# Redistribution of the transposed-probability copies between the vector and scalar engines, and a new place for the tensor engine's transposes within each head step

A Trainium2 kernel in raw Bass, reviewed for correctness before it was run.

## The reference

~~~python
import numpy as np
import jax
import jax.numpy as jnp
def _softmax(x, axis=-1):
    return jax.nn.softmax(x, axis=axis)
def _gelu(x):
    return jax.nn.gelu(x, approximate=True)
def _silu(x):
    return jax.nn.silu(x)
def _sigmoid(x):
    return jax.nn.sigmoid(x)
def _layernorm(x, axis=-1, eps=1e-05):
    m = jnp.mean(x, axis=axis, keepdims=True)
    v = jnp.var(x, axis=axis, keepdims=True)
    return (x - m) / jnp.sqrt(v + eps)
def _scatter_add(tgt, idx, src, axis=0):
    return tgt.at[idx].add(src)
def _segment_sum(src, seg, n):
    return jax.ops.segment_sum(src, seg, n)
kernel_name = 'mk_decoder_preln_d1_seqx_r8_259a26'
def setup_inputs(seed: int=0):
    np.random.seed(seed)
    _w = jnp.asarray
    def _rec_inputs():
        import jax
        import jax.numpy as jnp
        _rk = jax.random.key(seed)
        x = 7.22e-05 + 1 * jax.random.normal(jax.random.fold_in(_rk, 1), (32, 64, 256), jnp.float32)
        _lenS = 64 - jax.random.randint(jax.random.fold_in(_rk, 7), (32,), 0, max(1, 64 // 4) + 1, jnp.int32)
        _lenS2 = 64 - jax.random.randint(jax.random.fold_in(_rk, 8), (32,), 0, max(1, 64 // 4) + 1, jnp.int32)
        _ctx_2048P = jax.random.normal(jax.random.fold_in(_rk, 11), (32, 16, 256), jnp.float32)
        _ctx_2048c = jax.random.dirichlet(jax.random.fold_in(_rk, 511), 0.3 * jnp.ones((16,), jnp.float32), (32, 64))
        _ctx_2048t = jnp.einsum('bsk,bkd->bsd', _ctx_2048c, _ctx_2048P)
        _ctx_2048t = _ctx_2048t * jax.lax.rsqrt(jnp.mean(jnp.square(_ctx_2048t)) + 1e-12) * 0.953939
        ctx_2048 = -0.000514642 + 1.00011 * (_ctx_2048t + 0.3 * jax.random.normal(jax.random.fold_in(_rk, 611), (32, 64, 256), jnp.float32))
        return (x, ctx_2048)
    x, ctx_2048 = _rec_inputs()
    def _L0_attn_setup():
        import jax, jax.numpy as jnp
        import numpy as np
        D_MODEL = 256
        NUM_HEADS = 16
        NUM_GROUPS = 4
        HEAD_DIM = D_MODEL // NUM_HEADS
        ROPE_THETA = 10000.0
        def apply_rope(x):
            B, S, H, Dh = x.shape
            inv_freq = 1.0 / ROPE_THETA ** (jnp.arange(0, Dh, 2, dtype=jnp.float32) / Dh)
            pos = jnp.arange(S, dtype=jnp.float32)
            ang = pos[:, None] * inv_freq[None, :]
            cos = jnp.cos(ang)[None, :, None, :]
            sin = jnp.sin(ang)[None, :, None, :]
            x1 = x[..., 0::2]
            x2 = x[..., 1::2]
            r1 = x1 * cos - x2 * sin
            r2 = x1 * sin + x2 * cos
            return jnp.stack([r1, r2], axis=-1).reshape(B, S, H, Dh)
        key = jax.random.key(seed)
        kx, kq, kk, kv, ko = jax.random.split(key, 5)
        B, S = (4, 512)
        x = jax.random.normal(kx, (B, S, D_MODEL), dtype=jnp.float32)
        init = 0.02
        Wq = jax.random.normal(kq, (D_MODEL, D_MODEL), dtype=jnp.float32) * init
        Wk = jax.random.normal(kk, (D_MODEL, D_MODEL), dtype=jnp.float32) * init
        Wv = jax.random.normal(kv, (D_MODEL, D_MODEL), dtype=jnp.float32) * init
        Wo = jax.random.normal(ko, (D_MODEL, D_MODEL), dtype=jnp.float32) * init
        return {'x': x, 'Wq': Wq, 'Wk': Wk, 'Wv': Wv, 'Wo': Wo}
    _L0_attn_all = _L0_attn_setup()
    _L0_attn_in = {k: v for k, v in _L0_attn_all.items() if k in ('Wq', 'Wk', 'Wv', 'Wo')}
    del _L0_attn_all
    def _L0_xattn_setup():
        import jax, jax.numpy as jnp
        import numpy as np
        D_MODEL = 256
        NUM_HEADS = 16
        HEAD_DIM = D_MODEL // NUM_HEADS
        def _fq_sym(x, axis):
            s = jnp.max(jnp.abs(x), axis=axis, keepdims=True) / 127.0
            s = jnp.maximum(s, 1e-08)
            q = jnp.clip(jnp.round(x / s), -127.0, 127.0) * s
            return x + jax.lax.stop_gradient(q - x)
        def _fq_unsigned(x, axis):
            s = jnp.max(x, axis=axis, keepdims=True) / 255.0
            s = jnp.maximum(s, 1e-08)
            q = jnp.clip(jnp.round(x / s), 0.0, 255.0) * s
            return x + jax.lax.stop_gradient(q - x)
        key = jax.random.key(seed)
        ks = jax.random.split(key, 8)
        B, N, M, C = (2, 256, 64, D_MODEL)
        return {'x': jax.random.normal(ks[0], (B, N, C), jnp.float32), 'cond': jax.random.normal(ks[1], (B, M, C), jnp.float32), 'Wq': jax.random.normal(ks[2], (C, C), jnp.float32) * 0.02, 'bq': jnp.zeros((C,), jnp.float32), 'Wkv': jax.random.normal(ks[3], (C, 2 * C), jnp.float32) * 0.02, 'bkv': jnp.zeros((2 * C,), jnp.float32), 'Wp': jax.random.normal(ks[4], (C, C), jnp.float32) * 0.02, 'bp': jnp.zeros((C,), jnp.float32)}
    _L0_xattn_all = _L0_xattn_setup()
    _L0_xattn_in = {k: v for k, v in _L0_xattn_all.items() if k in ('Wq', 'bq', 'Wkv', 'bkv', 'Wp', 'bp')}
    del _L0_xattn_all
    def _L0_ffn_setup():
        import jax, jax.numpy as jnp
        import numpy as np
        NUM_EXPERTS = 8
        TOP_K = 2
        ROUTE_SCALE = 1.0
        DIM = 256
        HIDDEN = 128
        BATCH, SEQ = (4, 64)
        def _moe(x, gate, expert_bias, w1, w2, w3, shared_w1, shared_w2, shared_w3):
            bs, slen, dim = x.shape
            xt = x.reshape(-1, dim)
            scores = jax.nn.sigmoid((xt @ gate.T).astype(jnp.float32))
            _, sel = jax.lax.top_k(scores + expert_bias[None, :], TOP_K)
            top_scores = jnp.take_along_axis(scores, sel, axis=1) * ROUTE_SCALE
            flat_sel = sel.reshape(-1)
            order = jnp.argsort(flat_sel, stable=True)
            scores_sorted = top_scores.reshape(-1)[order]
            token_idx = order // TOP_K
            expert_ids = flat_sel[order]
            routed = xt[token_idx]
            routed = (routed.astype(jnp.float32) * scores_sorted[:, None]).astype(x.dtype)
            xb = routed.astype(jnp.bfloat16)
            out_r = jnp.zeros_like(routed)
            for e in range(NUM_EXPERTS):
                w1e = w1[e].astype(jnp.bfloat16)
                w2e = w2[e].astype(jnp.bfloat16)
                w3e = w3[e].astype(jnp.bfloat16)
                h = jax.nn.silu(xb @ w1e.T) * (xb @ w3e.T)
                oe = (h @ w2e.T).astype(routed.dtype)
                out_r = out_r + jnp.where((expert_ids == e)[:, None], oe, 0.0)
            hs = jax.nn.silu(xt @ shared_w1.T) * (xt @ shared_w3.T)
            out = hs @ shared_w2.T
            out = out.at[token_idx].add(out_r)
            return out.reshape(bs, slen, dim)
        key = jax.random.key(seed)
        ks = jax.random.split(key, 9)
        s = 0.02
        return {'x': jax.random.normal(ks[0], (BATCH, SEQ, DIM), jnp.float32), 'gate': jax.random.normal(ks[1], (NUM_EXPERTS, DIM), jnp.float32) * s, 'expert_bias': jnp.zeros((NUM_EXPERTS,), jnp.float32), 'w1': jax.random.normal(ks[2], (NUM_EXPERTS, HIDDEN, DIM), jnp.float32) * s, 'w2': jax.random.normal(ks[3], (NUM_EXPERTS, DIM, HIDDEN), jnp.float32) * s, 'w3': jax.random.normal(ks[4], (NUM_EXPERTS, HIDDEN, DIM), jnp.float32) * s, 'shared_w1': jax.random.normal(ks[5], (HIDDEN, DIM), jnp.float32) * s, 'shared_w2': jax.random.normal(ks[6], (DIM, HIDDEN), jnp.float32) * s, 'shared_w3': jax.random.normal(ks[7], (HIDDEN, DIM), jnp.float32) * s}
    _L0_ffn_all = _L0_ffn_setup()
    _L0_ffn_in = {k: v for k, v in _L0_ffn_all.items() if k in ('gate', 'expert_bias', 'w1', 'w2', 'w3', 'shared_w1', 'shared_w2', 'shared_w3')}
    del _L0_ffn_all
    return {'x': x, 'ctx_2048': ctx_2048, 'L0_attn_Wq': _L0_attn_in['Wq'], 'L0_attn_Wk': _L0_attn_in['Wk'], 'L0_attn_Wv': _L0_attn_in['Wv'], 'L0_attn_Wo': _L0_attn_in['Wo'], 'L0_xattn_Wq': _L0_xattn_in['Wq'], 'L0_xattn_bq': _L0_xattn_in['bq'], 'L0_xattn_Wkv': _L0_xattn_in['Wkv'], 'L0_xattn_bkv': _L0_xattn_in['bkv'], 'L0_xattn_Wp': _L0_xattn_in['Wp'], 'L0_xattn_bp': _L0_xattn_in['bp'], 'L0_ffn_gate': _L0_ffn_in['gate'], 'L0_ffn_expert_bias': _L0_ffn_in['expert_bias'], 'L0_ffn_w1': _L0_ffn_in['w1'], 'L0_ffn_w2': _L0_ffn_in['w2'], 'L0_ffn_w3': _L0_ffn_in['w3'], 'L0_ffn_shared_w1': _L0_ffn_in['shared_w1'], 'L0_ffn_shared_w2': _L0_ffn_in['shared_w2'], 'L0_ffn_shared_w3': _L0_ffn_in['shared_w3']}
def reference(x, ctx_2048, L0_attn_Wq, L0_attn_Wk, L0_attn_Wv, L0_attn_Wo, L0_xattn_Wq, L0_xattn_bq, L0_xattn_Wkv, L0_xattn_bkv, L0_xattn_Wp, L0_xattn_bp, L0_ffn_gate, L0_ffn_expert_bias, L0_ffn_w1, L0_ffn_w2, L0_ffn_w3, L0_ffn_shared_w1, L0_ffn_shared_w2, L0_ffn_shared_w3):
    import jax
    import jax.numpy as jnp
    def _L0_attn_ref(x, Wq, Wk, Wv, Wo):
        import jax, jax.numpy as jnp
        import numpy as np
        D_MODEL = 256
        NUM_HEADS = 16
        NUM_GROUPS = 4
        HEAD_DIM = D_MODEL // NUM_HEADS
        ROPE_THETA = 10000.0
        def apply_rope(x):
            B, S, H, Dh = x.shape
            inv_freq = 1.0 / ROPE_THETA ** (jnp.arange(0, Dh, 2, dtype=jnp.float32) / Dh)
            pos = jnp.arange(S, dtype=jnp.float32)
            ang = pos[:, None] * inv_freq[None, :]
            cos = jnp.cos(ang)[None, :, None, :]
            sin = jnp.sin(ang)[None, :, None, :]
            x1 = x[..., 0::2]
            x2 = x[..., 1::2]
            r1 = x1 * cos - x2 * sin
            r2 = x1 * sin + x2 * cos
            return jnp.stack([r1, r2], axis=-1).reshape(B, S, H, Dh)
        B, S, _ = x.shape
        H, G, Dh = (NUM_HEADS, NUM_GROUPS, HEAD_DIM)
        q = (x @ Wq.T).reshape(B, S, H, Dh)
        k = (x @ Wk.T).reshape(B, S, H, Dh)
        v = (x @ Wv.T).reshape(B, S, H, Dh)
        q = apply_rope(q)
        k = apply_rope(k)
        q = q.reshape(B, S, G, H // G, Dh).transpose(0, 1, 3, 2, 4).reshape(B, S, H, Dh)
        scores = jnp.einsum('bshd,bstd->bsht', q, k) / jnp.sqrt(jnp.asarray(Dh, x.dtype))
        probs = jax.nn.softmax(scores, axis=-1)
        attn = jnp.einsum('bsht,bstd->bshd', probs, v).reshape(B, S, H * Dh)
        return attn @ Wo.T
    def _L0_xattn_ref(x, cond, Wq, bq, Wkv, bkv, Wp, bp):
        import jax, jax.numpy as jnp
        import numpy as np
        D_MODEL = 256
        NUM_HEADS = 16
        HEAD_DIM = D_MODEL // NUM_HEADS
        def _fq_sym(x, axis):
            s = jnp.max(jnp.abs(x), axis=axis, keepdims=True) / 127.0
            s = jnp.maximum(s, 1e-08)
            q = jnp.clip(jnp.round(x / s), -127.0, 127.0) * s
            return x + jax.lax.stop_gradient(q - x)
        def _fq_unsigned(x, axis):
            s = jnp.max(x, axis=axis, keepdims=True) / 255.0
            s = jnp.maximum(s, 1e-08)
            q = jnp.clip(jnp.round(x / s), 0.0, 255.0) * s
            return x + jax.lax.stop_gradient(q - x)
        B, N, C = x.shape
        H, hd = (NUM_HEADS, HEAD_DIM)
        q = (x @ Wq + bq).reshape(1, B * N, H, hd)
        kv = (cond @ Wkv + bkv).reshape(1, -1, 2, H, hd)
        k, v = (kv[:, :, 0], kv[:, :, 1])
        scale = 1.0 / np.sqrt(hd).astype(np.float32)
        q = jnp.transpose(q * scale, (0, 2, 1, 3))
        k = jnp.transpose(k, (0, 2, 1, 3))
        v = jnp.transpose(v, (0, 2, 1, 3))
        q = _fq_sym(q, axis=-1)
        k = _fq_sym(k, axis=-1)
        v = _fq_sym(v, axis=2)
        attn = jnp.einsum('bhqd,bhkd->bhqk', q, k)
        attn = jax.nn.softmax(attn.astype(jnp.float32), axis=-1)
        attn = _fq_unsigned(attn, axis=-1)
        out = jnp.einsum('bhqk,bhkd->bhqd', attn, v)
        out = jnp.transpose(out, (0, 2, 1, 3)).reshape(B, N, C)
        return out @ Wp + bp
    def _L0_ffn_ref(x, gate, expert_bias, w1, w2, w3, shared_w1, shared_w2, shared_w3):
        import jax, jax.numpy as jnp
        import numpy as np
        NUM_EXPERTS = 8
        TOP_K = 2
        ROUTE_SCALE = 1.0
        DIM = 256
        HIDDEN = 128
        BATCH, SEQ = (4, 64)
        def _moe(x, gate, expert_bias, w1, w2, w3, shared_w1, shared_w2, shared_w3):
            bs, slen, dim = x.shape
            xt = x.reshape(-1, dim)
            scores = jax.nn.sigmoid((xt @ gate.T).astype(jnp.float32))
            _, sel = jax.lax.top_k(scores + expert_bias[None, :], TOP_K)
            top_scores = jnp.take_along_axis(scores, sel, axis=1) * ROUTE_SCALE
            flat_sel = sel.reshape(-1)
            order = jnp.argsort(flat_sel, stable=True)
            scores_sorted = top_scores.reshape(-1)[order]
            token_idx = order // TOP_K
            expert_ids = flat_sel[order]
            routed = xt[token_idx]
            routed = (routed.astype(jnp.float32) * scores_sorted[:, None]).astype(x.dtype)
            xb = routed.astype(jnp.bfloat16)
            out_r = jnp.zeros_like(routed)
            for e in range(NUM_EXPERTS):
                w1e = w1[e].astype(jnp.bfloat16)
                w2e = w2[e].astype(jnp.bfloat16)
                w3e = w3[e].astype(jnp.bfloat16)
                h = jax.nn.silu(xb @ w1e.T) * (xb @ w3e.T)
                oe = (h @ w2e.T).astype(routed.dtype)
                out_r = out_r + jnp.where((expert_ids == e)[:, None], oe, 0.0)
            hs = jax.nn.silu(xt @ shared_w1.T) * (xt @ shared_w3.T)
            out = hs @ shared_w2.T
            out = out.at[token_idx].add(out_r)
            return out.reshape(bs, slen, dim)
        return _moe(x, gate, expert_bias, w1, w2, w3, shared_w1, shared_w2, shared_w3)
    x = x + _L0_attn_ref(_layernorm(x, axis=-1), L0_attn_Wq, L0_attn_Wk, L0_attn_Wv, L0_attn_Wo)
    x = x + _L0_xattn_ref(_layernorm(x, axis=-1), ctx_2048, L0_xattn_Wq, L0_xattn_bq, L0_xattn_Wkv, L0_xattn_bkv, L0_xattn_Wp, L0_xattn_bp)
    x = x + _L0_ffn_ref(_layernorm(x, axis=-1), L0_ffn_gate, L0_ffn_expert_bias, L0_ffn_w1, L0_ffn_w2, L0_ffn_w3, L0_ffn_shared_w1, L0_ffn_shared_w2, L0_ffn_shared_w3)
    return x
_drawn_inputs = setup_inputs
def setup_inputs(seed=0):
    import zlib
    import numpy as np
    out = dict(_drawn_inputs(seed))
    spreads = {'L0_xattn_bq': (0.0, 0.8),
     'L0_xattn_bkv': (0.0, 0.1),
     'L0_xattn_bp': (0.0, 0.1),
     'L0_ffn_expert_bias': (0.0, 0.8)}
    factors = {'ctx_2048': 5.791,
     'L0_attn_Wq': 8.0,
     'L0_attn_Wk': 8.0,
     'L0_xattn_Wq': 8.0,
     'L0_xattn_Wkv': 6.607,
     'L0_ffn_gate': 8.0,
     'L0_ffn_w1': 8.0,
     'L0_ffn_w2': 8.0,
     'L0_ffn_w3': 8.0,
     'L0_ffn_shared_w1': 4.875,
     'L0_ffn_shared_w2': 4.819,
     'L0_ffn_shared_w3': 4.799}
    for name, (base, spread) in spreads.items():
        noise = np.random.default_rng([zlib.crc32(name.encode()), seed]).standard_normal(out[name].shape)
        drawn = base * np.exp(spread * noise) if base else spread * noise
        out[name] = jnp.asarray(drawn.astype(out[name].dtype))
    for name, factor in factors.items():
        out[name] = (out[name] * factor).astype(out[name].dtype)
    return out
~~~

## The kernel before

This version passed the check below.

Parts that the change does not touch are left out, as marked.

~~~python
from contextlib import ExitStack
import numpy as np
import concourse.bass as bass
from concourse import mybir
F32 = mybir.dt.float32
BF16 = mybir.dt.bfloat16
F16 = mybir.dt.float16
U16 = mybir.dt.uint16
I32 = mybir.dt.int32
ALU = mybir.AluOpType
ACT = mybir.ActivationFunctionType
AX = mybir.AxisListType
P = 128
D = 256
C = D // P
H = 16
HD = D // H
G = 4
E = 8
EG = 4
F = 128
NTOK = 32 * 64
T = NTOK // P
SEQ = 64
KEYS = 512
HALF = NTOK // 2
RING = 4
LAG = 4
TURN = 2
DVE_KEEPS = (11, 12, 13, 14)
EPS = 1e-5
FOLDED = (1, 2, 5, 6, 9, 10, 13, 14)
LN255 = float(np.log(255.0))
MAGIC = 1.5 * 2.0 ** 23
FLOOR = 1e-8
MARK = 3e38
UNIT = 2.0 ** -24
class Tile:
    def __init__(self, idx):
        self.idx, self.par = idx, idx % 2
    def __add__(self, n):
        return Tile(self.idx + n)
    def starts(self):
        return self.idx == 0
    def exists(self):
        return 0 <= self.idx < T
    def count(self, n, extra=0):
        return self.idx * n + extra
    def due(self, n, extra=0):
        return self.idx * n + extra if self.idx * n + extra > 0 else None
    def pairs(self, n, extra=0):
        return self.idx // 2 * n + extra
def over_tiles(body):
    for t in range(T + 2):
        body(Tile(t))
def layer_kernel(nc, a):
    with ExitStack() as ctx:
        def sb(name, shape, dt=F32):
            return ctx.enter_context(nc.sbuf_tensor(name, shape, dt))
        def sem(name):
            return ctx.enter_context(nc.semaphore(name))
        ident = sb("ident", [P, P])
        ident_bf = sb("ident_bf", [P, P], BF16)
        ident_f16 = sb("ident_f16", [P, P], F16)
        rope_cos = sb("rope_cos", [P, HD])
        rope_sin = sb("rope_sin", [P, HD])
        ones_row = sb("ones_row", [1, P])
        minus_half = sb("minus_half", [P, 1])
        minus_one = sb("minus_one", [P, 1])
        earlier = sb("earlier", [P, E, E])
        w_qkv = sb("w_qkv", [P, C, 3 * D])
        w_o = sb("w_o", [P, C, D])
        w_xq = sb("w_xq", [P, C, D])
        b_xq = sb("b_xq", [1, D])
        early = sb("early", [P, 4 * D])
        w_kv = early[:].rearrange("p (c n) -> p c n", c=C)
        b_k = sb("b_k", [1, D])
        b_v = sb("b_v", [P, C])
        w_p = sb("w_p", [P, C, D])
        b_p = sb("b_p", [1, D])
        w_gate = sb("w_gate", [P, C, E])
        b_expert = sb("b_expert", [P, E])
        w_s1 = sb("w_s1", [P, C, F])
        w_s3 = sb("w_s3", [P, C, F])
        w_s2 = sb("w_s2", [F, D])
        w_1 = sb("w_1", [P, E, C, F], BF16)
        w_3 = sb("w_3", [P, E, C, F], BF16)
        w_2 = sb("w_2", [F, E, D], BF16)
        v_max = sb("v_max", [P, C])
        v_scale = sb("v_scale", [P, C])
        v_inv = sb("v_inv", [P, C])
        k_scale = sb("k_scale", [P, 2 * H])
        k_inv = sb("k_inv", [P, 2 * H])
        keys = sb("keys", [P, H // 2, NTOK], BF16)
        values = sb("values", [P, T, H // 2, 3, HD], F16)
        def beside_zeros(buf, i, h):
            j = h // G % 2
            return buf[:, i, G * (h // (2 * G)) + h % G, j:j + 2, :].rearrange("p a d -> p (a d)")
        score = sb("score", [P, RING, NTOK])
        low = sb("low", [P, RING, 2])
        exp_bias = sb("exp_bias", [P, RING])
        prob = sb("prob", [P, RING, NTOK], F16)
        prob_t = sb("prob_t", [P, RING, T, P], F16)
        assert RING == 4
        cond_t = score[:, 0:2, :]
# ... lines 106 to 167 left out
        ps_score = ctx.enter_context(nc.psum_tensor("ps_score", [P, 2, 2, KEYS], F32))
        ps_pv = ctx.enter_context(nc.psum_tensor("ps_pv", [P, 512], F32))
        bank = {n: ctx.enter_context(nc.psum_tensor(f"ps_{n}", [P, 512], F32)) for n in (5, 6, 7)}
# ... lines 171 to 546 left out
        def _(act):
# ... lines 548 to 637 left out
            def exp_head(h, t):
# ... lines 639 to 647 left out
                act.activation(prob[:, s, :].bitcast(U16), score[:, s, :], ACT.Exp,
                               bias=exp_bias[:, s:s + 1], scale=-1.0,
                               accum_out=prob_sum[:, t.par, h:h + 1]).then_inc(prob_ready, 1)
            def keep_turned(h, t):
                act.wait_ge(turn_made, t.count(H, h + 1))
                if t.starts() and h == 0:
# ... lines 654 to 658 left out
                act.copy(prob_t[:, h % RING].rearrange("p k q -> p (k q)").bitcast(I32),
                         ps_score[:, slot(h + TURN, 2)].rearrange("p b k -> p (b k)").bitcast(I32)
                         ).then_inc(turn_kept, 1)
            def keep_xo(t):
# ... lines 663 to 673 left out
                if (due := t.due(1)) is not None:
                    act.wait_ge(out_done, due)
                act.copy(x_two[:], bank[6][:, 0:D]).then_inc(two_done, 1)
            def gate_exponentials(t):
                act.wait_ge(gate_made, t.count(1, 1))
                if (due := t.due(13, -11)) is not None:
                    act.wait_ge(gate_chain, due)
                act.activation(gate_exp[:], bank[5][:, 0:E], ACT.Exp, scale=-1.0).then_inc(gate_exped, 1)
            def shared_tanhs(t):
                act.wait_ge(shared_made, t.count(1, 1))
                if (due := t.due(2)) is not None:
                    act.wait_ge(shared_chain, due)
                act.activation(shared_tanh[:], bank[7][:, 0:P], ACT.Tanh, scale=0.5).then_inc(shared_tanhed, 1)
            def keep_gates(i, t):
                act.wait_ge(gate_spread, t.count(2, i + 1))
                if (due := t.due(2)) is not None:
                    act.wait_ge(routed_kept, due)
                act.copy(gate_wide[:, EG * i:EG * i + EG, :].rearrange("p e q -> p (e q)"), bank[6 + i][:, :]
                         ).then_inc(gate_kept, 1)
            def hidden_tanh(i, t):
                act.wait_ge(hidden_made, t.count(4, 2 * i + 1))
                if (due := t.due(4, 2 * i)) is not None:
                    act.wait_ge(hidden_chain, due)
                act.activation(tanh[:].rearrange("p e q -> p (e q)"), bank[(5, 7)[i]][:, :], ACT.Tanh, scale=0.5
                               ).then_inc(hidden_tanhed, 1)
            def body(t):
                a, n, m, o = t + 2, t + 1, t + -1, t + -2
                late = 2 if t.starts() else 0
                behind = late // 2
                for h in range(H):
                    if o.exists() and h == 1:
                        hidden_tanh(1, o)
                    if m.exists() and h == 15:
                        hidden_tanh(0, m)
                    if t.starts() and h == 2:
                        head_exp(n)
                    if a.exists():
                        if h == 1 + behind:
                            ln_apply(0, x_in[:, a.par, :], a)
                        if h == 2 + behind:
                            ln_keep(0, a)
                        if h == 4 + behind:
                            keep_qkv(0, a)
                        if h == 7:
                            keep_qkv(1, a)
                    if m.exists() and h == 2:
                        keep_xo(m)
                    if m.exists() and h == 6:
                        keep_two(m)
                    if n.exists() and h == 7 + late:
                        keep_ho(n)
                    if n.exists() and h == 8 + late:
                        keep_one(n)
                    if m.exists():
                        if h == 8:
                            ln_apply(2, x_two[:], m)
                        if h == 9:
                            ln_keep(2, m)
                        if h == 10:
                            gate_exponentials(m)
                    if n.exists():
                        if h == 10 + late:
                            ln_apply(1, x_one[:, n.par, :], n)
                        if h == 11 + late:
                            ln_keep(1, n)
                    if m.exists() and h == 12:
                        shared_tanhs(m)
                    if n.exists() and h == 13 + late:
                        keep_queries(n)
                    if m.exists() and t.exists() and h in (13, 14):
                        keep_gates(h - 13, m)
                    if a.exists() and h == 14:
                        head_exp(a)
                    if h >= TURN and t.exists() and h not in DVE_KEEPS:
                        keep_turned(h - TURN, t)
                    if h < TURN and m.exists():
                        keep_turned(H + h - TURN, m)
                    if t.exists():
                        exp_head(h, t)
            first, second = Tile(0), Tile(1)
            ln_apply(0, x_in[:, 0, :], first)
            ln_keep(0, first)
            keep_qkv(0, first)
            keep_qkv(1, first)
            act.wait_ge(kv_loaded, 16 * 3)
            for u in range(T // 2 + 2):
                if u == 5:
                    ln_apply(0, x_in[:, 1, :], second)
                    head_exp(first)
                if u == 6:
                    ln_keep(0, second)
                if u == 7:
                    keep_qkv(0, second)
                    keep_qkv(1, second)
                if u == 9:
                    keep_ho(first)
                keys_and_values(u)
            keep_one(first)
            ln_apply(1, x_one[:, 0, :], first)
            ln_keep(1, first)
            keep_values(0)
            keep_values(1)
            keep_queries(first)
            keep_values(2)
            keep_values(3)
            over_tiles(body)
        @block.vector
        def _(dve):
            def quantise_keys(u):
                kp = key_bank(u).rearrange("p (h d) -> p h d", d=HD)
                dve.wait_ge(k_product, u + 1)
                step = Tile(u)
                dve.tensor_reduce(k_max, kp, AX.X, ALU.max, apply_absolute_value=True
                    ).then_inc(k_chain, 1)
                dve.wait_ge(k_chain, step.count(6, 1))
                dve.tensor_scalar(k_scale[:], k_max, 1.0 / 127.0, FLOOR, ALU.mult, ALU.max
                    ).then_inc(k_chain, 1)
                dve.wait_ge(k_chain, step.count(6, 2))
                dve.reciprocal(k_inv[:], k_scale[:]).then_inc(k_chain, 1)
                dve.wait_ge(k_chain, step.count(6, 3))
                dve.tensor_tensor(kp, kp, over(k_inv[:], HD), ALU.mult).then_inc(k_chain, 1)
                dve.wait_ge(k_chain, step.count(6, 4))
                dve.tensor_scalar(key_bank(u), key_bank(u), MAGIC, MAGIC, ALU.add, ALU.subtract
                    ).then_inc(k_chain, 1)
                dve.wait_ge(k_chain, step.count(6, 5))
                dve.tensor_tensor(kp, kp, over(k_scale[:], HD), ALU.mult).then_inc(k_chain, 1)
                dve.wait_ge(k_chain, step.count(6, 6))
            def rest_of_keys(u):
                r = u % 2
                kp = key_bank(u).rearrange("p (h d) -> p h d", d=HD)
                dve.wait_ge(k_high, u + 1)
                dve.tensor_tensor(kp, kp, k_parts[:, r, :, :, 0, :].rearrange("p a h d -> p (a h) d"),
                                  ALU.subtract).then_inc(k_rested, 1)
            def low_part_of_keys(u):
                r = u % 2
                kp = key_bank(u).rearrange("p (h d) -> p h d", d=HD)
                dve.wait_ge(k_mid, u + 1)
                dve.tensor_tensor(k_parts[:, r, :, :, 2, :].rearrange("p a h d -> p (a h) d"), kp,
                                  k_parts[:, r, :, :, 1, :].rearrange("p a h d -> p (a h) d"),
                                  ALU.subtract).then_inc(k_split, 1)
            def keys_step(u):
                if u >= 2:
                    low_part_of_keys(u - 2)
                if u < T // 2:
                    quantise_keys(u)
                if 1 <= u <= T // 2:
                    rest_of_keys(u - 1)
            def value_maxima(c):
                dve.wait_ge(vt_kept, T // 4 * (c + 1))
                dve.tensor_reduce(v_max[:, c:c + 1], v_t[:, c, :], AX.X, ALU.max, apply_absolute_value=True
                                  ).then_inc(v_chain, 1)
# ... lines 825 to 914 left out
            def bias(h, t):
# ... lines 916 to 919 left out
                dve.tensor_scalar(exp_bias[:, s:s + 1], low[:, s, 0:1], low[:, s, 1:2], LN255, ALU.min, ALU.add
                                  ).then_inc(bias_ready, 1)
            def keep_turned(h, t):
                dve.wait_ge(turn_made, t.count(H, h + 1))
                if (due := t.due(H, h - RING + 1)) is not None:
                    dve.wait_ge(pv_done, due)
                dve.tensor_copy(prob_t[:, h % RING].rearrange("p k q -> p (k q)").bitcast(I32),
                                ps_score[:, slot(h + TURN, 2)].rearrange("p b k -> p (b k)").bitcast(I32)
                                ).then_inc(turn_kept, 1)
            def cross_sum(t):
# ... lines 930 to 946 left out
                dve.wait_ge(last_chain, 2)
                dve.scalar_tensor_tensor(out=biased, in0=sig, scalar=1.0, in1=b_expert[:], op0=ALU.mult, op1=ALU.add
                                         ).then_inc(last_chain, 1)
                dve.wait_ge(last_chain, 3)
                dve.max(best, biased).then_inc(last_chain, 1)
                dve.wait_ge(last_chain, 4)
                dve.memset(best[:, 2:8], -MARK).then_inc(last_chain, 1)
                dve.wait_ge(last_chain, 5)
                dve.match_replace(marked, best, biased, MARK).then_inc(last_chain, 1)
                dve.wait_ge(last_chain, 6)
                dve.wait_ge(gate_spread, t.count(2))
                dve.scalar_tensor_tensor(out=routed_gate[:], in0=marked, scalar=MARK, in1=sig, op0=ALU.is_equal,
                                         op1=ALU.mult).then_inc(last_chain, 1)
            def route_last(i, t):
                dve.wait_ge(gate_spread, t.count(2, i + 1))
                dve.wait_ge(ln_kept[2], t.count(1, 1))
                dve.wait_ge(hidden_made, t.count(4))
                dve.tensor_tensor(routed_t[:, EG * i:EG * i + EG], normed_t[:, 2].unsqueeze(1).to_broadcast([P, EG, C, P]),
                                  bank[6 + i][:, :].rearrange("p (e q) -> p e q", e=EG).unsqueeze(2).to_broadcast([P, EG, C, P]),
                                  ALU.mult).then_inc(routed_kept, 1)
            def silu_mul(t, chain, n, at, out, th, first_, second):
                dve.scalar_tensor_tensor(out=th, in0=th, scalar=1.0, in1=first_, op0=ALU.add, op1=ALU.mult
                                         ).then_inc(chain, 1)
                dve.wait_ge(chain, t.count(n, at + 1))
                dve.scalar_tensor_tensor(out=out, in0=th, scalar=0.5, in1=second, op0=ALU.mult, op1=ALU.mult
                                         ).then_inc(chain, 1)
            def shared_hidden(t):
                dve.wait_ge(shared_tanhed, t.count(1, 1))
                if (due := t.due(1)) is not None:
                    dve.wait_ge(moe_made, due)
                silu_mul(t, shared_chain, 2, 0, shared_h[:], shared_tanh[:], bank[7][:, 0:P],
                         bank[7][:, P:2 * P])
            def expert_hidden(i, t):
                dve.wait_ge(hidden_tanhed, t.count(2, i + 1))
                dve.wait_ge(hidden_made, t.count(4, 2 * i + 2))
                if (due := t.due(1)) is not None:
                    dve.wait_ge(moe_made, due)
                if (due := t.due(4, 2 * i)) is not None:
                    dve.wait_ge(hidden_chain, due)
                flat = lambda b: b.rearrange("p e q -> p (e q)")
                silu_mul(t, hidden_chain, 4, 2 * i, flat(expert_h[:, EG * i:EG * i + EG]), flat(tanh[:]),
                         bank[(5, 7)[i]][:, :], bank[(6, 5)[i]][:, :])
            def add_out(t):
                dve.wait_ge(moe_made, t.count(1, 1))
                if (due := t.due(16)) is not None:
                    dve.wait_ge(stored, due)
                dve.tensor_tensor(x_out[:], x_two[:], bank[6][:, 0:D], ALU.add).then_inc(out_done, 1)
            def loaded(t):
                dve.wait_ge(x_loaded[t.par], t.pairs(16, 16))
            def body(t):
                a, n, m, o = t + 2, t + 1, t + -1, t + -2
                late = 2 if t.starts() else 0
                for h in range(H):
                    if t.exists():
                        keep_scores(h, t)
                    if a.exists():
                        if h == 0:
                            loaded(a)
                            ln_gather(0, x_in[:, a.par, :], a)
                        if h == 11:
                            reduce_scores(0, a)
                        if h == 14:
                            reduce_scores(1, a)
                    if m.exists():
                        if h == (3 if t.exists() else 1):
                            cross_sum(m)
                    if n.exists():
                        if h == 0 and not t.starts():
                            sum_scores(n)
                        if h == 1 and not t.starts():
                            reduce_values(0, n)
                        if h == 4 and not t.starts():
                            reduce_values(1, n)
                    if t.exists():
                        bias(h, t)
                    if t.exists() and h in DVE_KEEPS:
                        keep_turned(h - TURN, t)
                    if t.starts():
                        if h == 0:
                            cast_experts(2)
                        if h == 1:
                            reduce_scores(1, n)
                            largest_score(n)
                        if h == 3:
                            sum_scores(n)
                            invert_sums(n)
                        if h in (6, 8):
                            reduce_values((h - 6) // 2, n)
                    if a.exists() and h == 0:
                        ln_combine(0, a)
                    if o.exists():
                        if h < 2:
                            expert_hidden(h, o)
                        if h == 2:
                            add_out(o)
                    if m.exists():
                        if h == 5:
                            cross_norm(m)
                        if h == 6:
                            dve.wait_ge(xo_projected, m.count(1, 1))
                            ln_gather(2, bank[6][:, 0:D], m)
                            ln_combine(2, m)
                    if n.exists() and not t.starts():
                        if h == 0:
                            invert_sums(n)
                    if n.exists() and h == 8 + late:
                        dve.wait_ge(ho_projected, n.count(1, 1))
                        ln_gather(1, one_bank(n)[:, 0:D], n)
                    if n.exists() and h == 8 + late:
                        ln_combine(1, n)
                    if m.exists():
                        if h == 10 and not t.exists():
                            choose_last(m)
                        if h == 13 and not t.exists():
                            route_last(0, m)
                        if h == 13:
                            shared_hidden(m)
                        if h == 14 and not t.exists():
                            route_last(1, m)
                    if n.exists() and h == 12 + late:
                        largest_query(n)
                        quantise_queries(n)
                    if a.exists():
                        if h == 14:
                            largest_score(a)
            first, second = Tile(0), Tile(1)
            loaded(first)
            ln_gather(0, x_in[:, 0, :], first)
            ln_combine(0, first)
            dve.memset(routed_both[:].bitcast(F32), 0.0).then_inc(rows_set, 1)
            dve.memset(q_parts[:], 0.0).then_inc(rows_set, 1)
            dve.wait_ge(rows_set, 2)
            for u in range(T // 2 + 2):
                keys_step(u)
                if u == 2:
                    reduce_scores(0, first)
                if u == 3:
                    loaded(second)
                    ln_gather(0, x_in[:, 1, :], second)
                    ln_combine(0, second)
                if u == 4:
                    reduce_scores(1, first)
                    largest_score(first)
                if u == 5:
                    value_maxima(0)
                if u == 6:
                    sum_scores(first)
                    invert_sums(first)
                    reduce_values(0, first)
                if u == 7:
                    cast_experts(0)
                if u == 8:
                    reduce_values(1, first)
# ... lines 1100 to 1111 left out
        def _(pe):
# ... lines 1113 to 1219 left out
            def scores(h, i, t):
                if h == 0:
                    pe.wait_ge(q_kept, t.count(2, 2))
                if (due := t.due(2 * H, 2 * h + (0 if i == 0 else -1))) is not None:
                    pe.wait_ge(score_kept, due)
                if i == 1 and (due := t.due(H, h - TURN)) is not None:
                    pe.wait_ge(turn_kept, due)
                for b in range(2):
# ... lines 1228 to 1230 left out
                mm.then_inc(score_made, 1)
            def turn(h, t):
                pe.wait_ge(prob_ready, t.count(H, h + 1))
                pe.wait_ge(score_kept, min(t.count(2 * H, 2 * (h + TURN) + 1), T * 2 * H))
                if (due := t.due(H, h - 1)) is not None:
                    pe.wait_ge(turn_kept, due)
                out = ps_score[:, slot(h + TURN, 2)].rearrange("p b k -> p (b k)").bitcast(F16)
                for i in range(T):
                    mm = pe.transpose(out[:, P * i:P * i + P], prob[:, h % RING, P * i:P * i + P], ident_f16[:])
# ... lines 1240 to 1264 left out
                    pe.wait_ge(out_done, due)
                pe.wait_ge(one_done, t.count(1, 1))
                out = bank[6][:, 0:D]
                product_chunks(out, [xo_t[:, c, :] for c in range(C)], [w_p[:, c, :] for c in range(C)], stop=False)
                pe.matmul(out, ident[:], x_one[:, t.par, :], start=False, stop=False)
                pe.matmul(out, ones_row[:], b_p[:], start=False, stop=True).then_inc(xo_projected, 1)
            def gate_and_shared(i, t):
                xt = [normed_t[:, 2, c, :] for c in range(C)]
                if i == 0:
                    pe.wait_ge(ln_kept[2], t.count(1, 1))
                    product_chunks(bank[5][:, 0:E], xt, [w_gate[:, c, :] for c in range(C)]).then_inc(gate_made, 1)
                    if (t + 2).exists():
                        pe.wait_ge(one_done, (t + 2).count(1, 1))
                    product_chunks(bank[7][:, 0:P], [w_s1[:, c, :] for c in range(C)], xt)
                else:
                    product_chunks(bank[7][:, P:2 * P], [w_s3[:, c, :] for c in range(C)], xt).then_inc(shared_made, 1)
            def spread_gates(i, t):
                if (t + 1).exists():
                    pe.wait_ge(gate_chain, t.count(13, 13))
                else:
                    pe.wait_ge(last_chain, 7)
                pe.wait_ge(two_done, t.count(1, 1))
                if i == 1:
                    pe.wait_ge(shared_chain, t.count(2, 2))
                for e in range(EG):
                    mm = pe.matmul(bank[6 + i][:, P * e:P * e + P], routed_gate[:, EG * i + e:EG * i + e + 1]
                                   .to_broadcast([P, P]), ident[:], start=True, stop=True)
                mm.then_inc(gate_spread, 1)
            def experts(i, j, t):
                b = ((5, 6), (7, 5))[i][j]
                pe.wait_ge(routed_kept, t.count(2, i + 1))
                if i == 0 and j == 0:
                    if t.starts():
                        pe.wait_ge(stage_cast, 3)
                    if (t + 2).exists():
                        pe.wait_ge(q_kept, (t + 2).count(2, 2))
                if i == 1 and j == 1:
                    pe.wait_ge(hidden_chain, t.count(4, 2))
                w = (w_1, w_3)[j]
                for e in range(EG):
                    mm = product_chunks(bank[b][:, P * e:P * e + P], [w[:, EG * i + e, c, :] for c in range(C)],
                                        [routed_t[:, EG * i + e, c, :] for c in range(C)])
                mm.then_inc(hidden_made, 1)
            def experts_out(t):
                pe.wait_ge(shared_chain, t.count(2, 2))
                pe.wait_ge(hidden_chain, t.count(4, 2))
                out = bank[6][:, 0:D]
                pe.matmul(out, shared_h[:], w_s2[:], start=True, stop=False)
                for e in range(E):
                    if e == EG:
                        pe.wait_ge(hidden_chain, t.count(4, 4))
                    mm = pe.matmul(out, expert_h[:, e, :], w_2[:, e, :], start=False, stop=(e == E - 1))
                mm.then_inc(moe_made, 1)
            def body(t):
                a, n, m, o = t + 2, t + 1, t + -1, t + -2
                late = 2 if t.starts() else 0
                behind = late // 2
                for h in range(H):
                    if t.starts() and h == 0:
                        pe.wait_ge(keys_ready, T)
                        pe.wait_ge(values_ready, 2)
                    if t.exists():
                        scores(h, 0, t)
                    if t.starts() and h == 0:
                        pe.wait_ge(values_ready, T // 4)
                    if t.starts() and h == LAG + 1:
                        pe.wait_ge(zeros_set, 1)
                    if h > LAG and h % 2 == 1 and t.exists():
                        times_values(h - LAG - 1, t)
                    if h < LAG and h % 2 == 1 and m.exists():
                        times_values(H + h - LAG - 1, m)
                    if o.exists() and h == 0:
                        experts(0, 1, o)
                    if t.exists():
                        scores(h, 1, t)
                    if h >= TURN and t.exists():
                        turn(h - TURN, t)
                    if h < TURN and m.exists():
                        turn(H + h - TURN, m)
                    if o.exists():
                        if h < 2:
                            experts(1, h, o)
                        if h == 2:
                            experts_out(o)
                    if a.exists():
                        if h == 2 + behind:
                            ln_turn(0, a)
                        if h - behind in (3, 4):
                            queries_or_keys(h - behind - 3, a)
                        if h in (5, 7):
                            own_values((h - 5) // 2, a)
                    if m.exists():
                        if h == 5:
                            sum_turn(m)
                        if h == 6:
                            xo_project(m)
                    if n.exists():
                        if h == 7 + late:
                            ho_turn(n)
                        if h == 8 + late:
                            ho_project(n)
                    if m.exists():
                        if h == 9:
                            ln_turn(2, m)
                        if h in (10, 11):
                            gate_and_shared(h - 10, m)
                    if n.exists():
                        if h == 11 + late:
                            ln_turn(1, n)
                        if h == 12 + late:
                            xq(n)
                        if h == 13 + late:
                            q_turn(n)
                    if m.exists():
                        if h in (13, 14):
                            spread_gates(h - 13, m)
                        if h == 15:
                            experts(0, 0, m)
            first, second = Tile(0), Tile(1)
            ln_turn(0, first)
            queries_or_keys(0, first)
            queries_or_keys(1, first)
            own_values(0, first)
            own_values(1, first)
            pe.wait_ge(kv_loaded, 16 * 3)
            pe.wait_ge(const_made, 3)
            pe.wait_ge(ident_cast, 2)
            for u in range(T // 2 + 2):
                if u < T // 4:
                    pe.wait_ge(cond_loaded[u], 16)
                keys_and_values(u)
                if u == 5:
                    ln_turn(0, second)
                if u == 6:
                    queries_or_keys(0, second)
                    queries_or_keys(1, second)
                    own_values(0, second)
                    own_values(1, second)
                if u == 8:
                    pe.wait_ge(w_loaded, 16 * 11)
                    ho_turn(first)
                    ho_project(first)
            ln_turn(1, first)
            xq(first)
            turn_values(0)
            turn_values(1)
            q_turn(first)
            turn_values(2)
            turn_values(3)
            over_tiles(body)
def kernel(x, ctx_2048, L0_attn_Wq, L0_attn_Wk, L0_attn_Wv, L0_attn_Wo, L0_xattn_Wq, L0_xattn_bq,
           L0_xattn_Wkv, L0_xattn_bkv, L0_xattn_Wp, L0_xattn_bp, L0_ffn_gate, L0_ffn_expert_bias,
           L0_ffn_w1, L0_ffn_w2, L0_ffn_w3, L0_ffn_shared_w1, L0_ffn_shared_w2, L0_ffn_shared_w3):
    import concourse.bacc as bacc
    from concourse.bass_utils import run_bass_kernel_spmd
    def chunked(w):
        return np.asarray(w).reshape(C, P, -1).transpose(1, 0, 2)
    def experts_in(w):
        return np.asarray(w).reshape(E, F, C, P).transpose(3, 0, 2, 1).reshape(P, E, C * F)
    turned = np.arange(D).reshape(C, 2, G, HD).transpose(0, 2, 1, 3).reshape(D)
    w_kv = np.asarray(L0_xattn_Wkv)
    b_kv = np.asarray(L0_xattn_bkv)
    pos = (np.arange(P) % SEQ).astype(np.float32)
    inv = (1.0 / np.float32(10000.0) ** (np.arange(0, HD, 2, dtype=np.float32) / HD)).astype(np.float32)
    ang = pos[:, None] * inv[None, :]
    cos = np.repeat(np.cos(ang), 2, axis=1).astype(np.float32)
    sin = np.stack([-np.sin(ang), np.sin(ang)], axis=2).reshape(P, HD).astype(np.float32)
    arrays = {
        "x": np.asarray(x).reshape(T, P, D),
        "cond_t": np.asarray(ctx_2048).reshape(T // 4, KEYS, C, P).transpose(0, 3, 2, 1),
        "w_qkv": chunked(np.concatenate([np.asarray(w).T for w in (L0_attn_Wq, L0_attn_Wk, L0_attn_Wv)], axis=1)),
        "w_o": chunked(np.asarray(L0_attn_Wo).T),
        "w_xq": chunked(L0_xattn_Wq),
        "b_xq": np.asarray(L0_xattn_bq).reshape(1, D),
        "w_kv": chunked(np.concatenate([w_kv[:, :D], w_kv[:, D:][:, turned]], axis=1)),
        "b_k": b_kv[:D].reshape(1, D),
        "b_v": b_kv[D:][turned].reshape(C, P).T,
        "w_p": chunked(np.asarray(L0_xattn_Wp)[turned]),
        "b_p": np.asarray(L0_xattn_bp).reshape(1, D),
        "w_gate": chunked(np.asarray(L0_ffn_gate).T),
        "b_expert": np.broadcast_to(np.asarray(L0_ffn_expert_bias).reshape(1, E), (P, E)),
        "w_1": experts_in(L0_ffn_w1),
        "w_3": experts_in(L0_ffn_w3),
        "w_2": np.asarray(L0_ffn_w2).transpose(2, 0, 1),
        "w_s1": chunked(np.asarray(L0_ffn_shared_w1).T),
        "w_s3": chunked(np.asarray(L0_ffn_shared_w3).T),
        "w_s2": np.asarray(L0_ffn_shared_w2).T,
        "rope_cos": cos,
        "rope_sin": sin,
        "ident": np.eye(P, dtype=np.float32),
        "earlier": np.broadcast_to(np.tril(np.ones((E, E), np.float32), -1), (P, E, E)),
    }
    arrays = {n: np.ascontiguousarray(v) for n, v in arrays.items()}
    nc = bacc.Bacc("TRN2", target_bir_lowering=False, num_devices=1)
    aps = {n: nc.dram_tensor(f"in_{n}", v.shape, F32, kind="ExternalInput").ap() for n, v in arrays.items()}
    aps["out"] = nc.dram_tensor("out_0", (T, P, D), F32, kind="ExternalOutput").ap()
# ... lines 1461 to 1464 left out
~~~

## The change

The copies of transposed probabilities from PSUM to `prob_t` are spread through a tile: the vector engine takes steps 2, 7, 10 and 15 instead of the run 11 to 14. The tensor engine issues `turn` last in each head step, after the projections, gating and expert products of that step. This gives the exponentials more time before their transpose, and side products no longer queue behind it. Both engines' bodies now handle the wrapped steps `h < TURN` through the same `DVE_KEEPS` test.

~~~diff
--- before.py
+++ after.py
@@ -26,9 +26,9 @@
 HALF = NTOK // 2
 RING = 4
 LAG = 4
 TURN = 2
-DVE_KEEPS = (11, 12, 13, 14)
+DVE_KEEPS = (2, 7, 10, 15)
 EPS = 1e-5
 FOLDED = (1, 2, 5, 6, 9, 10, 13, 14)
 LN255 = float(np.log(255.0))
 MAGIC = 1.5 * 2.0 ** 23
@@ -745,9 +745,9 @@
                     if a.exists() and h == 14:
                         head_exp(a)
                     if h >= TURN and t.exists() and h not in DVE_KEEPS:
                         keep_turned(h - TURN, t)
-                    if h < TURN and m.exists():
+                    if h < TURN and m.exists() and h not in DVE_KEEPS:
                         keep_turned(H + h - TURN, m)
                     if t.exists():
                         exp_head(h, t)
             first, second = Tile(0), Tile(1)
@@ -1018,10 +1018,12 @@
                         if h == 4 and not t.starts():
                             reduce_values(1, n)
                     if t.exists():
                         bias(h, t)
-                    if t.exists() and h in DVE_KEEPS:
+                    if h >= TURN and t.exists() and h in DVE_KEEPS:
                         keep_turned(h - TURN, t)
+                    if h < TURN and m.exists() and h in DVE_KEEPS:
+                        keep_turned(H + h - TURN, m)
                     if t.starts():
                         if h == 0:
                             cast_experts(2)
                         if h == 1:
@@ -1336,12 +1338,8 @@
                     if o.exists() and h == 0:
                         experts(0, 1, o)
                     if t.exists():
                         scores(h, 1, t)
-                    if h >= TURN and t.exists():
-                        turn(h - TURN, t)
-                    if h < TURN and m.exists():
-                        turn(H + h - TURN, m)
                     if o.exists():
                         if h < 2:
                             experts(1, h, o)
                         if h == 2:
@@ -1379,8 +1377,12 @@
                         if h in (13, 14):
                             spread_gates(h - 13, m)
                         if h == 15:
                             experts(0, 0, m)
+                    if h >= TURN and t.exists():
+                        turn(h - TURN, t)
+                    if h < TURN and m.exists():
+                        turn(H + h - TURN, m)
             first, second = Tile(0), Tile(1)
             ln_turn(0, first)
             queries_or_keys(0, first)
             queries_or_keys(1, first)
~~~

## The check

The check is the build for the chip, then a run in the instruction-level simulator with its race detector on. The run must end, and the outputs must be finite and agree with the reference within bounds. The ways it can end:

A. it passes
B. a data race: two accesses to the same memory (SBUF, PSUM or DRAM) that nothing orders, a PSUM bank conflict among them
C. a semaphore race: a wait that different increments can meet, or an increment or clear that is not ordered with a wait and can change what the wait sees
D. deadlock or hang: instructions wait on each other for ever, whether the build finds the cycle, the simulator stops, or the run times out
E. NaN or inf turns up in an output or on the way
F. wrong values: finite, but they differ from the reference by more than the check allows
G. a read of memory that was never written or still holds another tile's data, or an access out of bounds
H. the build refuses the kernel: no space, an operand or instruction that the hardware rules do not allow, or a check of the builder such as low-precision accumulation
I. the chip stops the program with an error

## The review, before the run

**Who raises `turn_kept`.** Scalar and vector engines both increment it, and the tensor engine waits on running totals. This is sound only if copy k+1 cannot finish before copy k.

While scores exist, that holds. `scores(h, 1, t)` waits for `t.due(H, h - TURN)`, which covers copies up to h-3. `turn(h - TURN, t)` still follows it in program order, so each copy starts after the previous one was counted. The wrap into the next tile is also covered. `scores(0, 1, t)` waits for 16t-2, which includes copy 13 of the tile before, and `scores(1, 1, t)` waits for 16t-1.

**The drain after the last tile (least trust).** T = 16, so the last tile is 15. In `body(Tile(16))`, `t.exists()` is false and no `scores` run. Only the wait inside `turn` is left, `t.due(H, h - 1)`, and it is one copy weaker.
- `turn(13)` runs at step 15 of tile 15. Step 15 is now in `DVE_KEEPS`, so copy 13 belongs to the vector engine and should raise `turn_kept` from 253 to 254.
- `turn(14)` runs at step 0 of the drain. It waits for `turn_kept` 253 (copies 0 to 12), `prob_ready` 255 and `score_kept` min(513, 512) = 512.
- None of these covers copy 13. `keep_scores(15)` and `bias(15)` precede that copy on the vector engine.
- `experts(0, 1, o)` and `experts(1, 0, o)` come before `turn(14)` but wait only on `routed_kept` for tile 14, which the vector engine does not raise.
- Copy 14 belongs to the scalar engine (step 0) and waits for `turn_made` 255.

Copies 13 and 14 therefore increment one semaphore from two engines with no order between them. `times_values(12, m)` at drain step 1 consumes heads 12 and 13 and must wait for 254. Either copy can supply that count. If copy 14 does, head 13's `prob_t` slot may be unfinished.

`turn(15)` also waits for 254. It is rescued by `experts(1, 1, o)`, which waits for `hidden_chain` after copy 13 on the vector queue, but `times_values(12)` comes before that rescue. Timing favours the right order, since sixteen expert matmuls and sixteen transposes separate the two copies, but no wait enforces it.

Before the change, copies 13, 14 and 15 were all on the scalar queue. The change of engine from copy 12 to copy 13 was ordered by `scores(15, 1)`.

**First tile.** Copy 0 of tile 0 moves to the vector engine. The scalar version has a branch `if t.starts() and h == 0:` whose body is not shown; the vector version has none. The likely content is a wait for earlier work to finish with the space of `prob_t`. If the wait guards work that nothing else orders before copy 0, this is a data race.

**Deadlock.** `turn(h-2)` now depends on all side work of step h, so that work must not need anything behind the matching copy.
- Step 2: `experts_out` needs vector step 1.
- Steps 7 and 8: `ho_project` needs `keep_ho` from scalar step 7.
- Step 10: `gate_and_shared` needs scalar steps 8 and 9. On tile 0, `ho_project` needs scalar step 9.
- Step 13: `q_turn` needs vector step 12 (on tile 0, step 15 needs step 14).
- Step 14: `spread_gates(1)` needs vector step 13, and `head_exp(a)` needs `largest_score(a)` on vector step 14, which has no copy now.
- Step 15: `experts(0, 0, m)` needs routing fed by scalar step 13.

The visible code shows no cycle.

**PSUM and rings.** `turn` waits for the score half that held its slot, and `scores(h, 1)` waits for the copy that empties the next one. Moving `turn` puts no other `ps_score` writer in between. The `pv_done` wait protects `prob_t` in the vector version as well.

**Counts, shapes, numerics.** Each of the sixteen copies per tile is made once. The copy remains an int32 bit move with unchanged shape, and no arithmetic changes.

Chances: A 0.14, B 0.14, C 0.61, D 0.05, E 0.01, F 0.02, G 0.02, H 0.005, I 0.005.

Forecast: C

## The result

The version failed with a semaphore race.

~~~text
SemaphoreRace: Activation (I-5831) increments semaphore 131:turn_kept from 254 to 255 and is not ordered after PE (I-22569)'s wait for it >= 254, which can be met by DVE (I-9455) (incremented it to 254) and also by this update: on hardware the wait may pass after either.
~~~

## The repair

A later version passed the same check. Against the failing version:

~~~diff
--- before.py
+++ after.py
@@ -21,19 +21,19 @@
 F = 128
 NTOK = 32 * 64
 T = NTOK // P
 SEQ = 64
 KEYS = 512
 HALF = NTOK // 2
 RING = 4
 LAG = 4
 TURN = 2
-DVE_KEEPS = (2, 7, 10, 15)
+DVE_KEEPS = (2, 5, 7, 10)
 EPS = 1e-5
 FOLDED = (1, 2, 5, 6, 9, 10, 13, 14)
 LN255 = float(np.log(255.0))
 MAGIC = 1.5 * 2.0 ** 23
 FLOOR = 1e-8
 MARK = 3e38
 UNIT = 2.0 ** -24
 class Tile:
     def __init__(self, idx):
~~~

## Why

**The lines.** The cause is `DVE_KEEPS = (2, 7, 10, 15)`, because it contains 15. Step 15 handles copy 13 through `keep_turned(h - TURN, t)`, so copy 13 moves from the scalar engine to the vector engine. Copies 14 and 15 of the same tile are made at steps 0 and 1 of the next trip through `keep_turned(H + h - TURN, m)`. Neither 0 nor 1 is in the tuple, so they stay on the scalar engine. Both engines raise the one semaphore `turn_kept`.

**The arithmetic.** T is 2048 / 128 = 16 and H is 16. On the last tile, index 15, copy 13 is increment 15·16 + 14 = 254 and copy 14 is 255. The message names the vector engine's increment to 254 and the scalar engine's from 254 to 255, which fits.

**Why only the last tile.** On every other tile, the next trip runs `scores(0, 1, t)` before `turn(14)`. It waits for `t.due(H, h - TURN)`, which is 16t - 2, so copy 13 of the tile before is counted before copy 14 can begin.

In the trip for index 16, `t.exists()` is false and no `scores` runs. `turn(14)` then has only its own waits:
- `turn_kept` at least `t.due(H, h - 1)` = 253, which covers copies 0 to 12;
- `prob_ready` at least 255;
- `score_kept` at least min(513, 512) = 512, which `keep_scores`, by its name (its body is left out), raises before copy 13 in the vector engine's order.

The scalar engine's copy 14 waits for `turn_made` 255, which `turn(14)` gives. Copies 13 and 14 may therefore finish in either order, and a wait for 254 may be met by either.

**Which wait.** Two places on the tensor engine at drain step 1 are candidates. `turn(15)` visibly waits for 15·16 + 14 = 254. Before it in code order stands `experts(1, 1, o)`, whose `hidden_chain` wait is met only after vector work queued behind copy 13. By then 254 is already reached. `times_values(12, m)` stands earlier still, before that rescue, and is the likelier one, but its waits are in the lines left out. The message's instruction number does not settle it.

**The repair.** Taking 15 out of the tuple removes the fault. The vector engine now makes copies 0, 3, 5 and 8, and the scalar engine makes 9 to 15. Increments 254, 255 and 256 come from one in-order queue, so 254 can mean only copy 13. This is a cure, since the two increments are now ordered by the engine that makes them. It restores the arrangement of the passing earlier version, where `(11, 12, 13, 14)` also left copies 13 to 15 on the scalar engine.

Adding 5 keeps the vector engine's share at four copies and has nothing to do with the fault.

The other edits remain in the version that passed: `turn` last in the step, copy 0 on the vector engine, and the new `h < TURN` branches. They do not fail the check by themselves. The vector engine's `h < TURN` branch never fires with either tuple, so it is not exercised. By reading, the old place of `turn` would not have ordered copies 13 and 14 in the drain either, since it adds no wait on copy 13. That combination was not run.

## On a chip

By the code and the tool's words "on hardware the wait may pass after either", this is a real ordering hole: if copy 14 finished first and the wait belongs to `times_values(12, m)`, head 13's slot of `prob_t` could be read before it is filled. The tensor engine does sixteen expert matmuls and sixteen transposes between `turn(13)` and the end of `turn(14)`, so the bad order may seldom occur. No chip run is shown.

## The review in hindsight

The forecast was right, and the deciding step was to look past the last tile. The review noted that in `body(Tile(16))` "no `scores` run" and that the wait left inside `turn` "is one copy weaker". It then counted copy 13 as 254 on the vector engine and copy 14 on the scalar engine, with `turn(14)` waiting only for 253. The tool reported the same two engines and the same 254; it does not name the 253.

It also checked that `experts(1, 1, o)` orders `turn(15)` after copy 13 but comes too late for `times_values(12)`. The statement that `times_values` "must wait for 254" was inferred from which heads it consumes, since its body is left out. The result fits but does not prove it.

The doubt about the `t.starts() and h == 0` branch on the first tile did not come true in the check. The repaired version still has the vector engine make copy 0, and it passes.

## What to carry to other kernels

When work that raises one counting semaphore is redistributed between two engines, check every hand-over from one engine to the other for a wait that counts the first engine's last increment before the second may start. Do this separately for the drain trips, where guards such as `t.exists()` drop instructions whose waits gave that order in the steady state. A count names a particular event only if no later increment can arrive first. Here the repair kept the tail of the sequence, copies 9 to 15, on the scalar engine's in-order queue; the hand-overs before that tail still depend on the waits in `scores`, and each must be checked as well.
